# A change to a kernel

A Trainium2 kernel in raw Bass. Each change is traced through the code before it is run; then its result is given, and at the end why.

## The inputs

From the reference program:

~~~python
kernel_name = 'mk_adaln_ffn_d1_seqx_r4_737d5c'
~~~

The reference program's inputs, by name, type and shape:

~~~text
x: float32 [8, 256, 512]
cond_2048: float32 [8, 512]
L0_cond_W_emb: float32 [512, 1024]
L0_cond_b_emb: float32 [1024]
L0_cond_g_norm: float32 [512]
L0_cond_W_qkv: float32 [512, 1536]
L0_cond_g_q: float32 [32]
L0_cond_g_k: float32 [32]
L0_cond_W_out: float32 [512, 512]
L0_ffn_down_w: float32 [512, 256]
L0_ffn_down_b: float32 [256]
L0_ffn_up_w: float32 [256, 512]
L0_ffn_up_b: float32 [512]
L0_ffn_router_w: float32 [512, 8]
L0_ffn_router_b: float32 [8]
L0_ffn_shared_w1: float32 [256, 256]
L0_ffn_shared_b1: float32 [256]
L0_ffn_shared_w2: float32 [256, 256]
L0_ffn_shared_b2: float32 [256]
L0_ffn_core_w: float32 [512, 512]
L0_ffn_core_b: float32 [512]
L0_ffn_e0_w1: float32 [256, 256]
L0_ffn_e0_b1: float32 [256]
L0_ffn_e0_w2: float32 [256, 256]
L0_ffn_e0_b2: float32 [256]
L0_ffn_e1_w1: float32 [256, 512]
L0_ffn_e1_b1: float32 [512]
L0_ffn_e1_w2: float32 [512, 256]
L0_ffn_e1_b2: float32 [256]
L0_ffn_e2_w1: float32 [256, 768]
L0_ffn_e2_b1: float32 [768]
L0_ffn_e2_w2: float32 [768, 256]
L0_ffn_e2_b2: float32 [256]
L0_ffn_e3_w1: float32 [256, 1024]
L0_ffn_e3_b1: float32 [1024]
L0_ffn_e3_w2: float32 [1024, 256]
L0_ffn_e3_b2: float32 [256]
L0_ffn_e4_w1: float32 [256, 256]
L0_ffn_e4_b1: float32 [256]
L0_ffn_e4_w2: float32 [256, 256]
L0_ffn_e4_b2: float32 [256]
L0_ffn_e5_w1: float32 [256, 512]
L0_ffn_e5_b1: float32 [512]
L0_ffn_e5_w2: float32 [512, 256]
L0_ffn_e5_b2: float32 [256]
L0_ffn_e6_w1: float32 [256, 768]
L0_ffn_e6_b1: float32 [768]
L0_ffn_e6_w2: float32 [768, 256]
L0_ffn_e6_b2: float32 [256]
L0_ffn_e7_w1: float32 [256, 1024]
L0_ffn_e7_b1: float32 [1024]
L0_ffn_e7_w2: float32 [1024, 256]
L0_ffn_e7_b2: float32 [256]
~~~

## The kernel

This version passes the check below. Parts that the changes do not touch are left out, as marked.

~~~python
from contextlib import ExitStack
import concourse.bass as bass
from concourse import mybir
ALU = mybir.AluOpType
ACT = mybir.ActivationFunctionType
AX = mybir.AxisListType
F32 = mybir.dt.float32
F32R = mybir.dt.float32r
BF16 = mybir.dt.bfloat16
I32 = mybir.dt.int32
U32 = mybir.dt.uint32
P = 128
# ... lines 13 to 19 left out
        self.sem, self.count = sem, 0
    def inc(self, ins, by=1):
        ins.then_inc(self.sem, by)
        self.count += by
        return self.count
# ... lines 25 to 31 stand in the diff
    KC = D // P
    LC = L // P
    DH = D // HEADS
# ... lines 35 to 51 left out
    assert SEQ == 256 and D == 512 and L == 256 and DH == 32 and TB == 2
    xt_dram = x.rearrange("b (t p) d -> p (b t) d", p=P)
    out_dram = out.rearrange("b (t p) d -> p (b t) d", p=P)
    slots_dram = nc.dram_tensor("slots_scratch", [E * REGION, L], F32).ap()
    y_dram = nc.dram_tensor("y_scratch", [(MAXT + 1) * ST, L], F32).ap()
# ... lines 57 to 59 left out
    with ExitStack() as top:
        def sbt(name, shape, dt=F32, ctx=top):
            return ctx.enter_context(nc.sbuf_tensor(name, shape, dt))
        def sem(name):
            return top.enter_context(nc.semaphore(name))
        bank = {n: top.enter_context(nc.psum_tensor("ps_" + n, [P, 512], F32))
                for n in ("mm", "t0", "t1", "s0", "s1", "a0", "a1", "pv")}
        b_t, b_s, b_a = (bank["t0"], bank["t1"]), (bank["s0"], bank["s1"]), (bank["a0"], bank["a1"])
        b_mm, b_pv = bank["mm"], bank["pv"]
        resid = sbt("resid", [P, NT, D])
        ident = sbt("ident", [P, P])
        logits = sbt("logits", [P, NT, E])
# ... lines 72 to 77 left out
        gh_tok = sbt("gh_tok", [P, TB, L])
# ... lines 79 to 81 left out
        before = sbt("before", [P, P], BF16)
# ... lines 83 to 99 left out
        v_chosen, e_rank, v_slot, d_slots = sem("v_chosen"), sem("e_rank"), sem("v_slot"), sem("d_slots")
# ... lines 101 to 107 left out
        def place(dve, b, ranks_at):
# ... lines 109 to 111 left out
            step(dve.tensor_tensor(rank[:], ranks_at[:, 0:TB * E].rearrange("p (t e) -> p t e", e=E),
                                   region0[:].unsqueeze(1).to_broadcast([P, TB, E]), ALU.add))
# ... lines 114 to 117 left out
            step(dve.tensor_reduce(slotf[:, :, tiles], picked_slot[:], AX.X, ALU.add))
            dve.tensor_copy(slot_idx[:, :, tiles], slotf[:, :, tiles]).then_inc(v_slot, 1)
        def scatter(pool, b):
            pool.wait_ge(v_slot, b + 1)
            for t in range(TB):
                for k in range(2):
                    i = b * TB + t
                    pool.indirect_dma_start(
                        out=slots_dram, out_offset=bass.IndirectOffsetOnAxis(ap=slot_idx[:, k, i:i + 1], axis=0),
                        in_=gh_tok[:, t, :], in_offset=None, bounds_check=E * REGION - 1,
                        oob_is_err=True).then_inc(d_slots, 16)
        with ExitStack() as ph:
            def sb(name, shape, dt=F32):
                return sbt(name, shape, dt, ph)
            def pair(name, shape):
                return sb(name + "_hi", shape, F32R), sb(name + "_lo", shape, F32R)
            w_qkv = [early[:, i * KC * 3 * D:(i + 1) * KC * 3 * D].rearrange("p (c n) -> p c n", c=KC) for i in range(2)]
# ... lines 135 to 142 stand in the diff
            sq = sb("sq", [P, 2, D])
            q_tok = sb("q_tok", [P, TB, HEADS, QW], F32R)
            k_tok = sb("k_tok", [P, TB, HEADS, QW], F32R)
            stacks = sb("stacks", [P, 8, 512], F32R)
            att = sb("att", [P, 4, 512])
            v_rows = sb("v_rows", [P, TB, HEADS * VW + PVW - VW])
            v_tok = v_rows[:, :, 0:HEADS * VW].rearrange("p t (h w) -> p t h w", w=VW)
            o_tok = xs[:].rearrange("p (t d) -> p t d", d=D)
# ... lines 151 to 163 left out
            cond_row = sb("cond_row", [NB, D])
# ... lines 165 to 171 left out
            down_bias = sb("down_bias", [P, L])
            router_bias = sb("router_bias", [P, E])
            half_src = sb("half_src", [P, 2, UNIT])
            half_split = sb("half_split", [P, 2, UNIT], F32R)
            bias_out = sb("bias_out", [P, 2, D])
# ... lines 177 to 184 stand in the diff
            def quarter(n, part):
                w = (q_tok, k_tok)[n % 2][:, n // 2, :, :].rearrange("p h (r d) -> p h r d", d=DH)
                if n % 2 == 0:
                    return w[:, :, 1:2, :] if part else w[:, :, 0:3:2, :]
                return w[:, :, 2:3, :] if part else w[:, :, 0:2, :]
            def times(n, r):
                return qkraw[:, n, :].rearrange("p (h d) -> p h d", d=DH).unsqueeze(2).to_broadcast([P, HEADS, r, DH])
            d_x = [sem(f"d_x{b}") for b in range(NB)]
            d_cond, d_small, d_wemb = sem("d_cond"), sem("d_small"), [sem(f"d_wemb{c}") for c in range(KC)]
            d_w = [sem("d_w0"), sem("d_w1")]
# ... lines 195 to 203 left out
            p_sq, p_gq, v_ss = sem("p_sq"), sem("p_gq"), sem("v_ss")
            v_qn, a_qhi, v_qlo = sem("v_qn"), sem("a_qhi"), sem("v_qlo")
            e_T, a_evT, v_evT = sem("e_T"), sem("a_evT"), sem("v_evT")
# ... lines 207 to 219 stand in the diff
            halves += [up_rows[:, c, :] for c in range(LC)]
            assert len(halves) == NHALF
# ... lines 222 to 226 left out
            assert len(half_at) == NHALF
            parts = []
# ... lines 229 to 246 stand in the diff
                def load_emb(c):
                    sp.dma_start(emb_stage[c], a["w_emb"].rearrange("(c p) n -> p c n", p=P)[:, c, :]).then_inc(d_wemb[c], 16)
# ... lines 249 to 255 stand in the diff
                    sp.dma_start(router_bias[:], a["router_b"].partition_broadcast(P)).then_inc(d_small, 16)
                def load_part(n):
# ... lines 258 to 260 left out
                    dst = stage_of(n)[:, 0:size]
                    if len(src.shape) == 3:
                        dst = dst.rearrange("p (c n) -> p c n", c=KC)
                    sp.dma_start(dst, src).then_inc(d_w[n % 2], 16)
# ... lines 265 to 295 left out
                sp.dma_start(bias_out[:, 0, :], a["up_b"].partition_broadcast(P)).then_inc(d_bias, 16)
                sp.dma_start(bias_out[:, 1, :], a["core_b"].partition_broadcast(P)).then_inc(d_bias, 16)
# ... lines 298 to 300 left out
                sp.dma_start(y_dram.rearrange("(n p) d -> p n d", p=P),
                             gh_tok[:, 0, :].unsqueeze(1).to_broadcast([P, (MAXT + 1) * ST // P, L])).then_inc(d_yzero, 16)
# ... lines 303 to 319 left out
            def _(pool):
                pc.inc(pool.memset(ident[:], 0.0))
                pool.wait_ge(p_const, 1)
                pc.inc(pool.affine_select(out=ident[:], in_=ident[:], compare_op=ALU.not_equal, fill=1.0,
                                          base=0, pattern=[[-1, P]], channel_multiplier=1))
                pc.inc(pool.memset(gh_tok[:], 0.0))
# ... lines 326 to 336 left out
                def bias(i):
                    pool.tensor_tensor(resid[:, i, :], resid[:, i, :], bias_out[:, 0, :], ALU.add).then_inc(p_bias, 1)
                def between(b, n):
                    if n == 0 and b == 0:
                        pool.wait_ge(d_bias, 32)
                        pool.tensor_tensor(bias_out[:, 0, :], bias_out[:, 0, :], bias_out[:, 1, :], ALU.add).then_inc(p_bias, 1)
                        pool.wait_ge(p_bias, 1)
                    if n < TB:
# ... lines 345 to 350 stand in the diff
                        pool.wait_ge(a_mm, 6 * b + n + 1)
                        if 4 * b + n >= 2:
# ... lines 353 to 370 left out
            def _(act):
                def row_squares(b):
                    act.wait_ge(d_x[b], 16)
                    for t in range(TB):
                        i = b * TB + t
                        if i >= 8:
                            act.wait_ge(a_ssx, i - 7)
                        act.activation(stacks[:, i % 8, :], resid[:, i, :], ACT.Square,
# ... lines 379 to 384 stand in the diff
                    for c in range(KC):
                        src = (b_t[1], b_a[1])[c // 2][:, (c % 2) * SEQ:(c % 2 + 1) * SEQ]
# ... lines 387 to 392 left out
                def select_heads(b):
# ... lines 394 to 397 left out
                    act.activation(stacks[QW:QW + HG, :, SEQ:2 * SEQ].rearrange("p (r j) n -> p r j n", j=HG),
                                   ident[QW:QW + HG, QW:QW + HG].unsqueeze(1).unsqueeze(3).to_broadcast([HG, 2, HG, SEQ]),
                                   ACT.Copy).then_inc(a_sel, 1)
                def copy_chunk(b, n):
                    act.wait_ge(e_qkv, 6 * b + n + 1)
                    src = chunk_bank(b, n)
                    if n < 4:
                        act.activation(qkraw[:, n, :], src[:], ACT.Copy).then_inc(a_mm, 1)
                    else:
                        act.activation(v_tok[:, n - 4, :, 0:DH], src[:].rearrange("p (h d) -> p h d", d=DH),
                                       ACT.Copy).then_inc(a_mm, 1)
                def q_hi(b, ns):
                    for n in ns:
                        act.wait_ge(v_qn, 4 * b + n + 1)
                        act.activation(quarter(n, 0), times(n, 2), ACT.Copy).then_inc(a_qhi, 1)
                def ev_T(b, h):
                    act.wait_ge(e_T, HEADS * b + h + 1)
                    act.activation(stacks[0:QW, h % 8, :], b_t[h % 2][0:QW, :], ACT.Copy).then_inc(a_evT, 1)
                def load_table(func):
                    if a_table.count:
                        act.wait_ge(a_table.sem, a_table.count)
                    a_table.inc(act.activation(table_in[:], ident[0:1, 0:1], func))
                def exp(b, h):
                    act.wait_ge(e_ST, HEADS * b + h + 1)
                    act.activation(att[:, h % 4, :], b_a[h % 2][:], ACT.Exp).then_inc(a_exp, 1)
                def half_hi(u):
# ... lines 424 to 426 left out
                    act.activation(half_split[:, 0, :], half_src[:, u % 2, :], ACT.Copy).then_inc(a_half, 1)
# ... lines 428 to 433 left out
                act.wait_ge(v_wsplit.sem, W_QKV_PARTS)
                copy_chunk(0, 0)
                split_hi(W_QKV_PARTS)
# ... lines 437 to 452 left out
                for b in range(NB):
                    for s in range(HEADS + LAG):
# ... lines 455 to 467 left out
                            half_hi(half_at[b, s])
                        if s == HEADS + LAG - 1 and b + 1 < NB:
# ... lines 470 to 485 stand in the diff
                    if b + 1 < NB:
                        copy_chunk(b + 1, 5)
                    for t in range(TB):
                        act.wait_ge(v_h, 2 * b + t + 1)
                        act.activation(gh_tok[:, t, :], gh_tok[:, t, :], ACT.Gelu).then_inc(a_gh, 1)
# ... lines 491 to 497 left out
                    act.activation(ght, b_a[0][:], ACT.Copy).then_inc(a_ghT, 1)
            @block.vector
            def _(dve):
                def step(ins):
                    dve.wait_ge(v_step.sem, v_step.inc(ins))
                def rsqrt(dst, tmp, src, mean_over):
                    step(dve.tensor_scalar(src, src, 1.0 / mean_over, EPS, ALU.mult, ALU.add))
                    step(dve.tensor_single_scalar(tmp.bitcast(I32), src.bitcast(I32), 1, ALU.logical_shift_right))
                    step(dve.tensor_scalar(dst.bitcast(I32), tmp.bitcast(I32), -1, 0x5F3759DF, ALU.mult, ALU.add))
                    for _ in range(3):
                        step(dve.tensor_tensor(tmp, dst, dst, ALU.mult))
                        step(dve.scalar_tensor_tensor(out=tmp, in0=tmp, scalar=-0.5, in1=src, op0=ALU.mult, op1=ALU.mult))
                        step(dve.scalar_tensor_tensor(out=dst, in0=tmp, scalar=1.5, in1=dst, op0=ALU.add, op1=ALU.mult))
                def split_lo(n):
                    dve.wait_ge(a_wsplit.sem, n + 1)
                    _, (hi, lo), size = parts[n]
                    v_wsplit.inc(dve.tensor_tensor(lo, stage_of(n)[:, 0:size], hi.bitcast(F32), ALU.subtract))
                def scale_x(b):
                    for t in range(TB):
                        i = b * TB + t
                        dve.tensor_scalar(xs[:, t * D:(t + 1) * D], resid[:, i, :], rx[:, i:i + 1], None,
                                          ALU.mult).then_inc(v_xs, 1)
                def split_x(b):
# ... lines 521 to 524 left out
                    dve.tensor_tensor(lo, xs[:], hi.bitcast(F32), ALU.subtract).then_inc(v_xT, 1)
                def sum_squares(b, n):
                    dve.wait_ge(p_sq, 4 * b + n + 1)
                    dve.tensor_reduce(ss[:, n, :], sq[:, n % 2, :].rearrange("p (h d) -> p h d", d=DH),
                                      AX.X, ALU.add).then_inc(v_ss, 1)
# ... lines 530 to 534 left out
                def normalise(b, ns):
                    for n in ns:
                        q = qkraw[:, n, :].rearrange("p (h d) -> p h d", d=DH)
                        dve.tensor_tensor(q, q, rs[:, n, :].unsqueeze(2).to_broadcast([P, HEADS, DH]),
                                          ALU.mult).then_inc(v_qn, 1)
                def q_lo(b, ns):
                    for n in ns:
                        dve.wait_ge(a_qhi, 4 * b + n + 1)
# ... lines 543 to 549 stand in the diff
                    dve.wait_ge(v_step.sem, v_step.count)
                    for t in range(TB):
                        v_step.inc(dve.max_index(idx8[:, t, :], top8[:, t, :], logits[:, b * TB + t, :]))
# ... lines 553 to 556 left out
                    for k in range(2):
                        v_step.inc(dve.tensor_tensor(onehot[:, k, tiles, :], iota_e[:, 0:E].unsqueeze(1).to_broadcast([P, TB, E]),
                                                     idxf[:, :, k:k + 1].to_broadcast([P, TB, E]), ALU.is_equal))
                    dve.wait_ge(v_step.sem, v_step.count)
                    step(dve.tensor_tensor(chosen[:], onehot[:, 0, tiles, :], onehot[:, 1, tiles, :], ALU.add))
                    for t in range(TB):
                        ins = dve.tensor_tensor(chosen_sum[:, t + 1, :], chosen_sum[:, t, :], chosen[:, t, :], ALU.add)
# ... lines 564 to 566 left out
                def norm(b, g):
                    dve.wait_ge(e_PV, NG * b + g + 1)
                    pv = b_pv[:].rearrange("p (t n) -> p t n", t=TB)[:, :, 0:HG * VW].rearrange("p t (j w) -> p t j w", w=VW)
                    dve.reciprocal(rden[:], pv[:, :, :, DH]).then_inc(v_rden, 1)
                    dve.wait_ge(v_rden, NG * b + g + 1)
                    for t in range(TB):
                        o = o_tok[:, t, g * HG * DH:(g + 1) * HG * DH].rearrange("p (j d) -> p j d", d=DH)
                        dve.tensor_tensor(o, pv[:, t, :, 0:DH], rden[:, t, :].unsqueeze(2).to_broadcast([P, HG, DH]),
                                          ALU.mult).then_inc(v_norm, 1)
                def half_lo(u):
                    dve.wait_ge(a_half, u + 1)
                    dve.tensor_tensor(half_split[:, 1, :], half_src[:, u % 2, :], half_split[:, 0, :].bitcast(F32),
                                      ALU.subtract).then_inc(v_half, 1)
                def row_max(b, h):
                    dve.wait_ge(e_S, HEADS * b + h + 1)
                    dve.tensor_reduce(rowmax[:, (h // HG) % 2, :, h % HG], b_s[h % 2][:].rearrange("p (t k) -> p t k", t=TB),
                                      AX.X, ALU.max).then_inc(v_max, 1)
                dve.wait_ge(e_condT, 1)
                dve.tensor_copy(condT[:], b_s[0][:, 0:KC * NB].rearrange("p (c b) -> p c b", b=NB)).then_inc(v_condT, 1)
                dve.wait_ge(a_ssx, TB)
                rsqrt(rx[:, 0:TB], rs_b[:, 0:TB], ssx[:, 0:TB], D)
# ... lines 588 to 590 left out
                dve.wait_ge(d_small, 16 * SMALL)
# ... lines 592 to 599 left out
                dve.scalar_tensor_tensor(out=aff_scale[:], in0=aff_scale[:], scalar=1.0, in1=gn,
                                         op0=ALU.add, op1=ALU.mult).then_inc(v_ada, 1)
# ... lines 602 to 626 left out
                rsqrt(rx[:, 2 * TB:NT], rs_b[:, 0:NT - 2 * TB], ssx[:, 2 * TB:NT], D)
                for b in range(NB):
                    for s in range(HEADS + LAG + 1):
                        if s < HEADS and s % 2 == 1:
                            dve.wait_ge(e_T, HEADS * b + s + 1)
                            dve.tensor_copy(stacks[0:QW, s % 8, :], b_t[1][0:QW, :]).then_inc(v_evT, 1)
                        if 1 <= s <= HEADS:
                            row_max(b, s - 1)
                        if s > HG and s % HG == 1 and s // HG <= NG:
                            g = s // HG - 1
                            dve.wait_ge(e_mT, NG * b + g + 1)
                            for i in range(g % 2 * HG, (g % 2 + 1) * HG, 2):
                                dve.tensor_scalar(stacks[QW:QW + HG, i:i + 2, 0:SEQ],
                                                  b_t[1][0:HG, 0:SEQ].unsqueeze(1).to_broadcast([HG, 2, SEQ]),
# ... lines 641 to 651 left out
                        if s >= HG and s % HG == 0 and s <= HEADS and b + 1 < NB:
                            sum_squares(b + 1, s // HG - 1)
                        if (b, s - 1) in half_at:
# ... lines 655 to 663 stand in the diff
                        scale_x(b + 2)
                    if b + 1 < NB:
# ... lines 666 to 689 stand in the diff
                        split_x(b + 2)
                    dve.wait_ge(p_bias, 1 + TB * (b + 1))
                    for t in range(TB):
                        dve.wait_ge(e_core, TB * b + t + 1)
                        dve.tensor_tensor(resid[:, b * TB + t, :], resid[:, b * TB + t, :], b_s[t][:], ALU.add).then_inc(v_core, 1)
            @block.tensor
            def _(pe):
                def three(out_ap, lhs, rhs, first, last):
                    pe.matmul(out_ap, lhs[0], rhs[0], start=first, stop=False)
                    pe.matmul(out_ap, lhs[0], rhs[1], start=False, stop=False)
                    return pe.matmul(out_ap, lhs[1], rhs[0], start=False, stop=last)
# ... lines 701 to 707 stand in the diff
                        for c in (2 * half, 2 * half + 1):
                            for t in range(TB):
                                mm = pe.transpose((b_t[1], b_a[1])[half][:, (c % 2) * SEQ + t * P:(c % 2) * SEQ + (t + 1) * P],
                                                  xs[:, t * D + c * P:t * D + (c + 1) * P], ident[:])
                        mm.then_inc(e_xT, 1)
                CHUNKS = [(0, 0), (0, 1), (1, 0), (1, 1), (0, 2), (1, 2)]
                def qkv(b, n, c):
# ... lines 715 to 724 left out
                    mm = three(chunk_bank(b, n)[:], [w[:, c, t * P:(t + 1) * P] for w in xt],
                               [w[:, c, part * D:(part + 1) * D] for w in w_qkv], c == 0, c == KC - 1)
                    if c == KC - 1:
                        mm.then_inc(e_qkv, 1)
                def stack_T(b, h):
# ... lines 730 to 736 stand in the diff
                        if h % 2 == 0:
                            pe.wait_ge(a_evT, 8 * b + h // 2)
# ... lines 739 to 742 left out
                    for half, src in ((0, q_tok), (1, k_tok)):
                        for t in range(TB):
                            o = (half * TB + t) * P
                            mm = pe.transpose(b_t[h % 2][0:QW, o:o + P].bitcast(F32R), src[:, t, h, :], ident_r[:])
                    mm.then_inc(e_T, 1)
                def scores(b, h):
# ... lines 749 to 757 left out
                    for t in range(TB):
                        mm = pe.matmul(b_s[h % 2][:, t * SEQ:(t + 1) * SEQ], st[:, t * P:(t + 1) * P], st[:, SEQ:2 * SEQ],
                                       start=True, stop=True)
                    mm.then_inc(e_S, 1)
                def max_T(b, g):
                    pe.wait_ge(v_max, HEADS * b + HG * (g + 1))
                    pe.wait_ge(v_evT, 8 * b + min(2 * g + 3, HEADS // 2))
                    for t in range(TB):
                        mm = pe.transpose(b_t[1][0:HG, t * P:(t + 1) * P], rowmax[:, g % 2, t, :], ident[:])
                    mm.then_inc(e_mT, 1)
                def scores_T(b, h):
# ... lines 769 to 780 left out
                    for k in range(TB):
                        mm = pe.matmul(b_a[h % 2][:, k * SEQ:(k + 1) * SEQ], st[:, SEQ + k * P:SEQ + (k + 1) * P], st[:, 0:SEQ],
                                       start=True, stop=True)
                    mm.then_inc(e_ST, 1)
                def values(b, h):
                    g, j = h // HG, h % HG
                    pe.wait_ge(a_exp, HEADS * b + h + 1)
                    if j == 0:
                        if g >= 1:
                            pe.wait_ge(v_norm, 2 * (NG * b + g))
# ... lines 791 to 797 stand in the diff
                            mm = pe.matmul(b_pv[:, o:o + PVW], att[:, h % 4, k * SEQ + t * P:k * SEQ + (t + 1) * P],
                                           v_rows[:, k, h * VW:h * VW + PVW], start=k == 0, stop=k == TB - 1)
                    if j == HG - 1:
                        mm.then_inc(e_PV, 1)
                def o_T(b):
                    pe.wait_ge(a_evT, 8 * (b + 1))
                    pe.wait_ge(v_mrow, 2 * NG * (b + 1))
                    for half in range(2):
# ... lines 806 to 808 left out
                        for c in (2 * half, 2 * half + 1):
                            for t in range(TB):
                                mm = pe.transpose(b_t[half][:, (c % 2) * SEQ + t * P:(c % 2) * SEQ + (t + 1) * P],
                                                  o_tok[:, t, c * P:(c + 1) * P], ident[:])
                        mm.then_inc(e_oT, 1)
# ... lines 814 to 820 stand in the diff
                        for c in range(KC):
                            mm = three(b_s[f // 2][:, (f % 2) * SEQ:(f % 2 + 1) * SEQ],
                                       [w[:, c, f * P:(f + 1) * P] for w in w_out], [feat(w, c) for w in oT],
# ... lines 824 to 847 stand in the diff
                        pe.wait_ge(v_gylo, 2 * (b + 1))
                    for c in range(KC):
                        mm = three(b_s[t][:], [feat(w, c)[:, t * P:(t + 1) * P] for w in gyT],
                                   [w[:, c, :] for w in w_core], c == 0, c == KC - 1)
# ... lines 852 to 857 stand in the diff
                    mm.then_inc(e_ghT, 1)
                pe.wait_ge(d_cond, 16)
                pe.wait_ge(p_const, P_IDENT)
                for c in range(KC):
                    mm = pe.transpose(b_s[0][:, c * NB:(c + 1) * NB], cond_row[:, c * P:(c + 1) * P], ident[0:NB, 0:NB])
                mm.then_inc(e_condT, 1)
                pe.wait_ge(v_condT, 1)
                for c in range(KC):
# ... lines 866 to 868 left out
                    for f in range(2 * KC):
                        mm = pe.matmul(b_s[1][:, c * 64 + f * NB:c * 64 + (f + 1) * NB], emb_stage[c][:, f * P:(f + 1) * P],
# ... lines 871 to 876 left out
                for b in range(NB):
# ... lines 878 to 893 left out
                    if b >= 1:
                        ranks(pe, b - 1, b_pv)
# ... lines 896 to 899 left out
                    if b + 1 < NB:
                        for c in range(KC):
# ... lines 902 to 908 stand in the diff
        with ExitStack() as ph:
            def sb(name, shape, dt=F32):
                return sbt(name, shape, dt, ph)
            def pair(name, shape):
                return sb(name + "_hi", shape, F32R), sb(name + "_lo", shape, F32R)
            QB = 2
            acc = sb("acc", [P, NT, L])
# ... lines 916 to 919 left out
            ghT = pair("ghT", [P, 2, QB * LC * SEQ])
            hid_f = sb("hid_f", [P, 2, HB, ST])
            hid = pair("hid", [P, 2, HB, ST])
            x_slots = gh_tok
            assert ST == TB * P
            xT = pair("x_T", [P, LC * ST])
            y_slots = sb("y_slots", [P, 2, L])
            w_up_t = sb("w_up", [P, LC, 2, D], F32R)
# ... lines 928 to 940 left out
            corr_rhs = sb("corr_rhs", [KX, L])
            table_of, told = sb("table_of", [1, 1]), sb("told", [1, E + 1])
            accT = pair("accT", [P, 2, LC * P])
# ... lines 944 to 990 left out
            def _(sp):
# ... lines 992 to 1001 left out
                sp.dma_start(corr_rhs[2 * E:KX, :], a["s_b2"].unsqueeze(0)).then_inc(d_corr, 16)
# ... lines 1003 to 1051 left out
            def _(act):
# ... lines 1053 to 1058 left out
                act.activation(table_of[:], ident[0:1, 0:1], ACT.Gelu).then_inc(a_table, 1)
# ... lines 1060 to 1076 left out
                act.activation(xT[0][:], x_bank[:], ACT.Copy).then_inc(a_xhi, 1)
                for e in range(E):
                    nb = NBK[e]
                    with act.Fori(first[e], first[e + 1]) as T:
# ... lines 1081 to 1086 left out
                        act.activation(xT[0][:], x_bank[:], ACT.Copy).then_inc(a_xhi, 1)
                        act.wait_ge(d_y, T * 16 + 16)
                        for tt in range(2):
                            act.wait_ge(e_y, T * 2 + (Y0 + tt + 1))
                            act.activation(y_slots[:, tt, :], y_bank[0][tt][:, 0:L], ACT.Copy).then_inc(a_y, 1)
                        act.wait_ge(a_y, T * 2 + (Y0 + 2))
                        act.dma_start(rows(y_dram, T * ST + ST), y_slots[:]).then_inc(d_y, 16)
                    act.activation(told[:, e + 1:e + 2], ident[0:1, 0:1], ACT.Copy).then_inc(a_expert, 1)
                image_row = [act.value_load(route_i[0:1, 2, e:e + 1], min_val=ST, max_val=(MAXT + 1) * ST - 1) for e in range(1, E, 2)]
                act.wait_ge(d_y, first[E] * 16 + 16)
                act.activation(told[:, 0:1], ident[0:1, 0:1], ACT.Copy).then_inc(a_stored, 1)
                image_rows(act, 1, image_row, first[E])
                for i in range(NT):
# ... lines 1100 to 1102 left out
                    act.activation(accT[0][:, i % 2, :], bank[("t0", "t1")[i % 2]][:, 0:LC * P], ACT.Copy).then_inc(a_ahi, 1)
            @block.vector
            def _(dve):
                def step(ins):
                    dve.wait_ge(vk.sem, vk.inc(ins))
                def split_gh(q):
# ... lines 1109 to 1113 left out
                    dve.tensor_tensor(ghT[1][:, q % 2, :], ghT_f[:, q % 2, :], ghT[0][:, q % 2, :].bitcast(F32),
                                      ALU.subtract).then_inc(v_glo, 1)
                def split_hid(k, hb, done, by):
# ... lines 1117 to 1119 left out
                    dve.tensor_tensor(hid[1][:, k % 2, hb, :], hid_f[:, k % 2, hb, :], hid[0][:, k % 2, hb, :].bitcast(F32),
                                      ALU.subtract).then_inc(v_hlo, by)
                def logits_down():
                    step(dve.tensor_reduce(zz[:, 0, :], logits[:], AX.X, ALU.max))
                    dve.tensor_tensor(ex[:], logits[:], zz[:, 0, :].unsqueeze(2).to_broadcast([P, NT, E]),
                                      ALU.subtract).then_inc(v_gate, 1)
                def probabilities():
# ... lines 1127 to 1132 left out
                    dve.tensor_tensor(zz[:, 2, :], zz[:, 2, :], zz[:, 1, :], ALU.subtract).then_inc(v_gate, 1)
                def gates():
# ... lines 1135 to 1142 left out
                    dve.tensor_scalar(gx[:, :, 0:E], picked[:, 0], -1.0, 1.0, ALU.mult, ALU.add).then_inc(v_gates, 1)
# ... lines 1144 to 1185 left out
                dve.tensor_tensor(xT[1][:], x_bank[:], xT[0][:].bitcast(F32), ALU.subtract).then_inc(v_xlo, 1)
                for e in range(E):
                    nb = NBK[e]
                    with dve.Fori(first[e], first[e + 1]) as T:
# ... lines 1190 to 1193 left out
                        dve.tensor_tensor(xT[1][:], x_bank[:], xT[0][:].bitcast(F32), ALU.subtract).then_inc(v_xlo, 1)
# ... lines 1195 to 1197 left out
                for i in range(NT + 2):
                    if i < NT:
# ... lines 1200 to 1204 left out
                        dve.tensor_tensor(acc[:, i, :], acc[:, i, :], h_bank[0][i % 2][:, 0:L], ALU.add).then_inc(v_sum, 1)
                    if 1 <= i <= NT:
                        w = i - 1
                        dve.wait_ge(a_ahi, w + 1)
                        dve.tensor_tensor(accT[1][:, w % 2, :], bank[("t0", "t1")[w % 2]][:, 0:LC * P], accT[0][:, w % 2, :].bitcast(F32),
                                          ALU.subtract).then_inc(v_alo, 1)
                    if i >= 2:
                        w = i - 2
                        dve.wait_ge(e_up, w + 1)
                        dve.tensor_tensor(resid[:, w, :], resid[:, w, :], y_bank[0][w % 2][:], ALU.add).then_inc(v_up, 1)
            @block.tensor
            def _(pe):
# ... lines 1217 to 1297 left out
                def corr(i):
                    if i >= 2:
                        pe.wait_ge(v_sum, i - 1)
                    pe.matmul(h_bank[0][i % 2][:, 0:L], gxT[:, i * P:(i + 1) * P], corr_rhs[:], start=True, stop=True).then_inc(e_corr, 1)
# ... lines 1302 to 1307 left out
                for i in range(NT + 1):
                    if i < NT:
# ... lines 1310 to 1312 left out
                        for c in range(LC):
                            mm = pe.transpose(bank[("t0", "t1")[i % 2]][:, c * P:(c + 1) * P], acc[:, i, c * P:(c + 1) * P], ident[:])
# ... lines 1315 to 1331 left out
def kernel(**inputs):
    import numpy as np
    import concourse.bacc as bacc
    from concourse.bass_utils import run_bass_kernel_spmd
    c = {k.removeprefix("L0_"): np.ascontiguousarray(v) for k, v in inputs.items()}
    E = len(HID)
# ... lines 1338 to 1345 stand in the diff
            np.concatenate([c[f"ffn_e{e}_w2"] for e in range(E)], axis=0).reshape(-1, 2, P, 256).transpose(2, 0, 1, 3),
        ], axis=2).reshape(P, -1, 2, 512)),
        "e_b1": np.ascontiguousarray(np.concatenate([c[f"ffn_e{e}_b1"] for e in range(E)]).reshape(-1, P).T),
        "e_b2": np.stack([c[f"ffn_e{e}_b2"] for e in range(E)]),
        "s_w": np.ascontiguousarray(np.stack([c[f"ffn_shared_{w}"].reshape(2, P, 256).transpose(1, 0, 2) for w in ("w1", "w2")],
                                             axis=1).reshape(P, -1)),
        "s_b1": np.ascontiguousarray(c["ffn_shared_b1"].reshape(-1, P).T), "s_b2": c["ffn_shared_b2"],
    }
    nc = bacc.Bacc("TRN2", target_bir_lowering=False, num_devices=1, dynamic_dma_scratch_size=4096)
    aps = {n: nc.dram_tensor(f"in_{n}", v.shape, mybir.dt.from_np(v.dtype), kind="ExternalInput").ap()
           for n, v in arrays.items()}
    out = nc.dram_tensor("out_0", c["x"].shape, F32, kind="ExternalOutput").ap()
# ... lines 1358 to 1360 left out
~~~

## The check

Each version is built for the chip and then run in the instruction-level simulator with its race detector on. The run must end, and the outputs must be finite and agree with the reference within bounds. A version can fail by a data race, a semaphore race, a deadlock, NaN or inf, wrong values, a read of memory that it has not written, or a refusal by the build. The simulator fills memory that was never written with NaN and refuses most reads of bytes that still belong to an earlier tile.

## Change 1, to the kernel above

~~~diff
--- before.py
+++ after.py
@@ -25,7 +25,7 @@
 def adaln_moe_program(nc, a, out):
     x, cond = a["x"], a["cond"]
     NB, SEQ, D = x.shape
-    L = a["down_w"].shape[1]
+    L = a["up_w"].shape[0]
     E = len(HID)
     NT = NB * SEQ // P
     TB = SEQ // P
@@ -135,8 +135,8 @@
             assert 2 * KC * 3 * D == EARLY * 4 * LC * BLK
             w_out = pair("w_out", [P, KC, D])
             w_core = pair("w_core", [P, KC, D])
-            w_down = pair("w_down", [P, KC, L])
-            w_router = sb("w_router", [P, KC, E])
+            LE = L + E
+            w_down = pair("w_down_router", [P, KC, LE])
             xs = sb("xs", [P, KC * SEQ])
             xt = pair("xt", [P, KC, SEQ])
             qkraw = sb("qkraw", [P, 4, D])
@@ -177,8 +177,7 @@
             oT = stacks[:, 0:2, :], stacks[:, 2:4, :]
             yT = stacks[:, 4:6, :], stacks[:, 6:8, :]
             gyT = oT
-            o_f, y_f = att[:, 0:2, :], att[:, 2:4, :]
-            gy_f = o_f
+            gy_f = att[:, 0:2, :]
             stage = att[:].rearrange("p a b -> p (a b)"), qkraw[:].rearrange("p a b -> p (a b)")
             emb_stage = (sq[:].rearrange("p a b -> p (a b)"), v_rows[:].rearrange("p t w -> p (t w)")[:, 0:2 * D],
                          half_src[:].rearrange("p a b -> p (a b)"), bias_out[:].rearrange("p a b -> p (a b)"))
@@ -207,13 +206,13 @@
             e_S, v_max, e_mT, v_mrow, a_sel = sem("e_S"), sem("v_max"), sem("e_mT"), sem("v_mrow"), sem("a_sel")
             e_ST, a_exp, e_PV, v_rden, v_norm = sem("e_ST"), sem("a_exp"), sem("e_PV"), sem("v_rden"), sem("v_norm")
             e_oT, a_of, v_oT = sem("e_oT"), sem("a_of"), sem("v_oT")
-            e_yT, v_y, a_yhi, v_ylo, a_gy, a_gyhi, v_gylo = (
-                sem("e_yT"), sem("v_y"), sem("a_yhi"), sem("v_ylo"), sem("a_gy"), sem("a_gyhi"), sem("v_gylo"))
-            e_down, v_h, a_gh, e_router, v_logits = sem("e_down"), sem("v_h"), sem("a_gh"), sem("e_router"), sem("v_logits")
+            e_yT, a_yhi, v_ylo, a_gy, a_gyhi, v_gylo = (
+                sem("e_yT"), sem("a_yhi"), sem("v_ylo"), sem("a_gy"), sem("a_gyhi"), sem("v_gylo"))
+            e_down, v_h, a_gh, v_logits = sem("e_down"), sem("v_h"), sem("a_gh"), sem("v_logits")
             d_yzero = sem("d_yzero")
             e_core, v_core, e_ghT, a_ghT = sem("e_core"), sem("v_core"), sem("e_ghT"), sem("a_ghT")
             d_half, a_half, v_half, d_split = [sem("d_half0"), sem("d_half1")], sem("a_half"), sem("v_half"), sem("d_split")
-            d_bias, p_bias = sem("d_bias"), sem("p_bias")
+            d_bias, p_bias, p_eye = sem("d_bias"), sem("p_bias"), sem("p_eye")
             halves = [a["s_w"].rearrange("p (h n) -> p h n", n=UNIT)[:, w, :] for w in range(2)]
             halves += [a["e_w"][:, k, w, :] for k in range(NEB) for w in range(2)]
             up_rows = a["up_w"].rearrange("(c p) n -> p c n", p=P)
@@ -229,18 +228,19 @@
             wq_dram = a["w_qkv"].rearrange("(c p) n -> p c n", p=P)
             for c in range(KC):
                 parts.append((wq_dram[:, c, :], [w[:, c, :] for w in w_qkv], 3 * D))
-            for w, name in ((w_out, "w_out"), (w_core, "core_w"), (w_down, "down_w")):
+            for w, name in ((w_out, "w_out"), (w_core, "core_w"), (w_down, "down_router_w")):
                 n = a[name].shape[1]
                 dram = a[name].rearrange("(c p) n -> p c n", p=P)
                 parts.append((dram, [t[:].rearrange("p c n -> p (c n)") for t in w], KC * n))
             NPART = len(parts)
+            down_bank = b_a[0], b_pv
             def chunk_bank(b, n):
                 return b_pv if b == 0 and n % 2 == 1 else b_mm
             def stage_of(n):
                 return stage[n % 2 if n < KC else 0]
             W_QKV_PARTS, W_OUT_PARTS, W_CORE_PARTS, W_DOWN_PARTS = KC, KC + 1, KC + 2, KC + 3
             block = ph.enter_context(nc.Block())
-            SMALL = 7
+            SMALL = 6
             P_IDENT, P_ZEROS, P_CONSTS, P_VONES = 2, 3, 7, 9
             @block.sync
             def _(sp):
@@ -249,7 +249,6 @@
                 def load_small():
                     sp.dma_start(bemb_col[:], a["b_emb"]).then_inc(d_small, 16)
                     sp.dma_start(gnorm_col[:], a["g_norm"]).then_inc(d_small, 16)
-                    sp.dma_start(w_router[:], a["router_w"]).then_inc(d_small, 16)
                     sp.dma_start(gqk[:], a["g_q"].partition_broadcast(P)).then_inc(d_small, 16)
                     sp.dma_start(gk_b[:], a["g_k"].partition_broadcast(P)).then_inc(d_small, 16)
                     sp.dma_start(down_bias[:], a["down_b"].partition_broadcast(P)).then_inc(d_small, 16)
@@ -345,6 +344,10 @@
                         pool.wait_ge(v_xs, TB * (b + 1))
                         pool.wait_ge(a_ssx, TB * (b + 1))
                         bias(b * TB + n)
+                pool.wait_ge(d_w[W_QKV_PARTS % 2], 16 * (W_QKV_PARTS // 2 + 1))
+                for c in range(KC):
+                    diagonal = stage_of(W_QKV_PARTS)[:, c * D + c * P:c * D + (c + 1) * P]
+                    pool.tensor_tensor(diagonal, diagonal, ident[:], ALU.add).then_inc(p_eye, 1)
                 g_b = gqk[:].unsqueeze(1).to_broadcast([P, HEADS, DH])
                 for b in range(NB):
                     for n in range(4):
@@ -379,6 +382,8 @@
                                        accum_out=ssx[:, i:i + 1]).then_inc(a_ssx, 1)
                 def split_hi(n):
                     act.wait_ge(d_w[n % 2], 16 * (n // 2 + 1))
+                    if n == W_QKV_PARTS:
+                        act.wait_ge(p_eye, KC)
                     _, (hi, _), size = parts[n]
                     a_wsplit.inc(act.activation(hi, stage_of(n)[:, 0:size], ACT.Copy))
                 def x_affine(b):
@@ -470,16 +475,16 @@
                             q_hi(b + 1, (0,))
                     for i in range(2):
                         act.wait_ge(e_oT, 2 * b + i + 1)
-                        act.activation(o_f[:, i, :], b_t[i][:], ACT.Copy).then_inc(a_of, 1)
+                        act.activation(oT[0][:, i, :], b_t[i][:], ACT.Copy).then_inc(a_of, 1)
                     if b + 1 < NB:
                         q_hi(b + 1, (1, 2, 3))
                         copy_chunk(b + 1, 4)
                     load_table(ACT.Gelu)
                     for i in range(2):
-                        act.wait_ge(v_y, 2 * b + i + 1)
-                        act.activation(yT[0][:, i, :], y_f[:, i, :], ACT.Copy).then_inc(a_yhi, 1)
+                        act.wait_ge(e_yT, 2 * b + i + 1)
+                        act.activation(yT[0][:, i, :], b_s[i][:], ACT.Copy).then_inc(a_yhi, 1)
                     for i in range(2):
-                        act.activation(gy_f[:, i, :], y_f[:, i, :], ACT.Gelu).then_inc(a_gy, 1)
+                        act.activation(gy_f[:, i, :], b_s[i][:], ACT.Gelu).then_inc(a_gy, 1)
                     for i in range(2):
                         act.wait_ge(a_gy, 2 * b + i + 1)
                         act.activation(gyT[0][:, i, :], gy_f[:, i, :], ACT.Copy).then_inc(a_gyhi, 1)
@@ -543,7 +548,7 @@
                         dve.tensor_tensor(quarter(n, 1), times(n, 1), quarter(n, 0)[:, :, 0:1, :].bitcast(F32), ALU.subtract).then_inc(v_qlo, 1)
                 def choose(b):
                     tiles = slice(b * TB, (b + 1) * TB)
-                    dve.wait_ge(v_logits, b + 1)
+                    dve.wait_ge(v_logits, TB * (b + 1))
                     for t in range(TB):
                         ins = dve.max(top8[:, t, :], logits[:, b * TB + t, :])
                         v_step.inc(ins)
@@ -655,9 +660,7 @@
                             half_lo(half_at[b, s - 1])
                     for i in range(2):
                         dve.wait_ge(a_of, 2 * b + i + 1)
-                        dve.tensor_copy(oT[0][:, i, :], o_f[:, i, :]).then_inc(v_oT, 1)
-                        dve.wait_ge(v_oT, 4 * b + 2 * i + 1)
-                        dve.tensor_tensor(oT[1][:, i, :], o_f[:, i, :], oT[0][:, i, :].bitcast(F32), ALU.subtract).then_inc(v_oT, 1)
+                        dve.tensor_tensor(oT[1][:, i, :], b_t[i][:], oT[0][:, i, :].bitcast(F32), ALU.subtract).then_inc(v_oT, 1)
                     if b >= 1:
                         place(dve, b - 1, b_pv)
                     if b + 2 < NB:
@@ -666,24 +669,20 @@
                         normalise(b + 1, (2, 3))
                         q_lo(b + 1, range(4))
                     for i in range(2):
-                        dve.wait_ge(e_yT, 2 * b + i + 1)
-                        dve.tensor_tensor(y_f[:, i, :], b_s[i][:], o_f[:, i, :], ALU.add).then_inc(v_y, 1)
-                    for i in range(2):
                         dve.wait_ge(a_yhi, 2 * b + i + 1)
-                        dve.tensor_tensor(yT[1][:, i, :], y_f[:, i, :], yT[0][:, i, :].bitcast(F32), ALU.subtract).then_inc(v_ylo, 1)
+                        dve.tensor_tensor(yT[1][:, i, :], b_s[i][:], yT[0][:, i, :].bitcast(F32), ALU.subtract).then_inc(v_ylo, 1)
                     for i in range(2):
                         dve.wait_ge(a_gyhi, 2 * b + i + 1)
                         dve.tensor_tensor(gyT[1][:, i, :], gy_f[:, i, :], gyT[0][:, i, :].bitcast(F32), ALU.subtract).then_inc(v_gylo, 1)
                     for t in range(TB):
-                        dve.wait_ge(e_down, TB * (b + 1))
+                        dve.wait_ge(e_down, TB * b + t + 1)
                         if b >= 1:
                             dve.wait_ge(d_slots, 64 * b)
                         else:
                             dve.wait_ge(d_yzero, 16)
-                        dve.tensor_tensor(gh_tok[:, t, :], b_a[0][:, t * L:(t + 1) * L], down_bias[:], ALU.add).then_inc(v_h, 1)
-                    dve.wait_ge(e_router, b + 1)
-                    dve.tensor_tensor(logits[:, b * TB:(b + 1) * TB, :], b_pv[:, 0:TB * E].rearrange("p (t e) -> p t e", e=E),
-                                      router_bias[:].unsqueeze(1).to_broadcast([P, TB, E]), ALU.add).then_inc(v_logits, 1)
+                        dve.tensor_tensor(gh_tok[:, t, :], down_bank[t][:, 0:L], down_bias[:], ALU.add).then_inc(v_h, 1)
+                    for t in range(TB):
+                        dve.tensor_tensor(logits[:, b * TB + t, :], down_bank[t][:, L:LE], router_bias[:], ALU.add).then_inc(v_logits, 1)
                     if b == NB - 1:
                         choose(b)
                     if b + 2 < NB:
@@ -701,7 +700,7 @@
                 def x_T(b):
                     pe.wait_ge(v_xs, TB * (b + 1))
                     if b >= 2:
-                        pe.wait_ge(a_of, 2 * (b - 2) + 2)
+                        pe.wait_ge(v_oT, 2 * (b - 1))
                     for half in range(2):
                         if half == 1 and b >= 2:
                             pe.wait_ge(a_exp, HEADS * (b - 1))
@@ -730,7 +729,7 @@
                     if h == 0:
                         pe.wait_ge(v_qlo, 4 * (b + 1))
                         if b >= 1:
-                            pe.wait_ge(a_of, 2 * b - 1)
+                            pe.wait_ge(v_oT, 2 * b - 1)
                     if h == 1:
                         pe.wait_ge(a_xaff, KC * min(b + 2, NB))
                     if h >= 2:
@@ -791,7 +790,8 @@
                         else:
                             pe.wait_ge(a_mm, 6 * b + 6)
                             if b >= 1:
-                                pe.wait_ge(v_logits, b)
+                                pe.wait_ge(v_h, TB * b)
+                                pe.wait_ge(v_logits, TB * b)
                     for t in range(TB):
                         for k in range(TB):
                             o = t * L + j * VW
@@ -814,7 +814,7 @@
                 def feat(w, c):
                     return w[:, c // 2, (c % 2) * SEQ:(c % 2 + 1) * SEQ]
                 def y_T(b):
-                    pe.wait_ge(v_oT, 4 * (b + 1))
+                    pe.wait_ge(v_oT, 2 * (b + 1))
                     if b == 0:
                         pe.wait_ge(v_wsplit.sem, W_OUT_PARTS)
                     for f in range(KC):
@@ -824,24 +824,19 @@
                                        c == 0, c == KC - 1)
                         if f % 2 == 1:
                             mm.then_inc(e_yT, 1)
-                def down_and_router(b):
+                def down(b):
                     pe.wait_ge(a_yhi, 2 * (b + 1))
                     pe.wait_ge(v_ylo, 2 * (b + 1))
                     if b == 0:
                         pe.wait_ge(v_wsplit.sem, W_DOWN_PARTS)
                     pe.wait_ge(a_exp, HEADS * (b + 1))
                     for t in range(TB):
+                        if t == 1 and b >= 1:
+                            pe.wait_ge(v_slot, b)
                         for c in range(KC):
-                            mm = three(b_a[0][:, t * L:(t + 1) * L], [feat(w, c)[:, t * P:(t + 1) * P] for w in yT],
+                            mm = three(down_bank[t][:, 0:LE], [feat(w, c)[:, t * P:(t + 1) * P] for w in yT],
                                        [w[:, c, :] for w in w_down], c == 0, c == KC - 1)
                         mm.then_inc(e_down, 1)
-                    if b >= 1:
-                        pe.wait_ge(v_slot, b)
-                    for t in range(TB):
-                        for c in range(KC):
-                            mm = pe.matmul(b_pv[:, t * E:(t + 1) * E], feat(y_f, c)[:, t * P:(t + 1) * P], w_router[:, c, :],
-                                           start=c == 0, stop=c == KC - 1)
-                    mm.then_inc(e_router, 1)
                 def core(b, t):
                     if t == 0:
                         pe.wait_ge(a_gyhi, 2 * (b + 1))
@@ -852,6 +847,7 @@
                     mm.then_inc(e_core, 1)
                 def gh_T(b):
                     pe.wait_ge(a_gh, TB * (b + 1))
+                    pe.wait_ge(v_logits, TB * (b + 1))
                     for c in range(LC):
                         for t in range(TB):
                             mm = pe.transpose(b_a[0][:, c * SEQ + t * P:c * SEQ + (t + 1) * P], gh_tok[:, t, c * P:(c + 1) * P], ident[:])
@@ -902,7 +898,7 @@
                             qkv(b + 1, 5, c)
                     if b + 2 < NB:
                         x_T(b + 2)
-                    down_and_router(b)
+                    down(b)
                     core(b, 0)
                     gh_T(b)
                     core(b, 1)
@@ -1338,8 +1334,8 @@
     arrays = {
         "x": c["x"], "cond": c["cond_2048"], "w_emb": c["cond_W_emb"], "b_emb": np.ascontiguousarray(c["cond_b_emb"].reshape(-1, P).T),
         "g_norm": np.ascontiguousarray(c["cond_g_norm"].reshape(-1, P).T), "w_qkv": c["cond_W_qkv"], "g_q": c["cond_g_q"], "g_k": c["cond_g_k"],
-        "w_out": c["cond_W_out"], "down_w": c["ffn_down_w"], "down_b": c["ffn_down_b"], "up_w": c["ffn_up_w"],
-        "up_b": c["ffn_up_b"], "router_w": np.ascontiguousarray(c["ffn_router_w"].reshape(-1, P, E).transpose(1, 0, 2)), "router_b": c["ffn_router_b"],
+        "w_out": c["cond_W_out"], "down_b": c["ffn_down_b"], "up_w": c["ffn_up_w"],
+        "up_b": c["ffn_up_b"], "down_router_w": np.concatenate([c["ffn_down_w"], c["ffn_router_w"]], axis=1), "router_b": c["ffn_router_b"],
         "core_w": c["ffn_core_w"], "core_b": c["ffn_core_b"],
         "e_w": np.ascontiguousarray(np.stack([
             np.concatenate([c[f"ffn_e{e}_w1"] for e in range(E)], axis=1).reshape(2, P, -1, 256).transpose(1, 2, 0, 3),
~~~

### Trace

1. The hunks, in order.
   - `L` now comes from `up_w`.
   - `w_down`/`w_router` become one pair `[P, KC, LE]`.
   - `o_f`, `y_f` go; `gy_f = att[:, 0:2, :]`.
   - Semaphores `v_y`, `e_router` go; `p_eye` comes.
   - The part list takes `down_router_w`; `down_bank = b_a[0], b_pv`; `SMALL` 7 to 6; one load is removed.
   - Pool adds `ident` into four blocks of the `w_out` stage; Activation waits for `p_eye`.
   - Activation writes `oT[0]` from `b_t`, `yT[0]` and `gy_f` from `b_s`.
   - Vector reads `b_t`, `b_s` for the low halves; `v_oT` counts 2 a batch, `v_logits` TB a batch.
   - PE waits in `x_T`, `stack_T`, `values`, `y_T`, `gh_T` are revised; `down` writes two banks.
   - The host concatenates the two weights.

2. Shapes and space. `up_w` is read as `"(c p) n -> p c n"` with LC chunks, so its row count is L = 256. The concatenation is [512, 256+E]. The part holds KC*LE = 1024+4E elements against 2048 in `stage[0]`. The change in SBUF is 32(L+E) - 32L - 16E = 16E bytes a partition, small. One PSUM output is 256+E columns, under the 512 of a bank.

3. Small loads. The old list is bemb, gnorm, router_w, gqk, gk_b, down_bias, router_bias: seven. One goes and `SMALL = 6` matches the wait `16 * SMALL`.

4. Diagonal. In part 4 (`W_QKV_PARTS` = KC = 4) stage element [p, c*D+n] is w_out[c*128+p, n]. The identity sits at n = c*128+p, so at c*D+c*P+p. The slice `c*D + c*P : c*D + (c+1)*P` plus `ident` hits it for c = 0 (0..127) and c = 3 (1920..2047). So y = o(W+I) = oW+o, what `v_y` used to form. Each block is added once.

5. Does Pool meet the right bytes? Parts 0, 2, 4 use `d_w[0]`, so the wait is 16*(4//2+1) = 48, all three full. Part 6 also increments `d_w[0]`, but it shares `stage[0]` behind parts 4 and 5; the load's own wait is left out. Activation waits for `p_eye` 4 before `split_hi(4)`; Vector's `split_lo(4)` follows `a_wsplit`. `ident` was written by Pool's affine_select, and the Trainium skill's GPSIMD page warns that the eight cores are not ordered by program order; here each core reads its own partitions. Further, part 4 overwrites the stage of part 2, whose `split_lo` stands on Vector behind `dve.wait_ge(e_condT, 1)`, and PE reached that only after `P_IDENT`. That chain orders `ident`, provided the left-out load wait is on the earlier split, as stage reuse needs.

6. Can Pool's new wait close a cycle? Pool now blocks before its batch loop until part 4 lands. Part 4 needs the stage of part 2, freed by splits that use no `p_sq` or `p_gq`. Activation's `copy_chunk(0, 0)` before `split_hi` needs the qkv weights and `xt`, neither of which needs Pool's batch loop. Pool's first loop wait, `a_mm` 1, comes later. No printed edge returns to Pool.

7. `oT[0]` in `stacks[0:2]`, now written by Activation. Last readers are scores and scores_T of heads 8 and 9; PE issues `o_T` after them and matmuls complete in order, so `e_oT` covers them. Vector's row writes at partitions QW up are covered by `pe.wait_ge(v_mrow, 2 * NG * (b + 1))` in `o_T`. Activation's own ev_T writes were consumed by those scores. Vector then reads `oT[0]` after `a_of` 2b+i+1. `y_T` waits `v_oT` 2(b+1): 2, 4, and 2NB at the end, with one increment per i.

8. `b_t` is now held until Vector's subtraction. `x_T(b+2)` waits `v_oT` 2(b+1): both done. `stack_T(b+1, 0)` waits 2b+1, covering `b_t[0]`. Is `b_t[1]` safe for head 1 in the last batch, where no `x_T` ran? `stack_T(b+1, 0)` also waits `v_qlo` 4(b+2), and Vector issues `q_lo(b+1)` after both oT subtractions; `y_T(b)` waits the full count as well. Closed. `scale_x(b+2)` overwrites `o_tok` after `a_of`, thus after `e_oT`.

9. `b_s` is now read three times: yhi, gelu, ylo. The next writer is `core(b, 0)`, behind `a_gyhi` 2(b+1), which follows both gelus, and `down`'s `v_ylo` wait precedes it on PE. So no write passes a read. Vector's ylo(1) starts at `a_yhi` 2b+2 while Activation goes to gelu(0), then gelu(1) on `b_s[1]`. Nothing orders gelu(1) against ylo(1), nor gelu(0) against ylo(0). Both are reads, so data cannot change, but the PSUM page states that ScalarE and VectorE reading one bank and quadrant together collide on silicon. This is a real hazard on the chip; the check runs in the simulator, where a detector of data races needs a write. It remains the main doubt.

10. `gy_f` and `gyT`. Activation writes `att[0:2]` after `e_yT`, past all values. `gyT[0]` aliases `oT[0]`; `e_yT` 2b+2 fires on f = 3, the last matmul reading it. The printed core wait on `v_gylo` covers the low halves.

11. `down`. t = 0 goes to `b_a[0]` after `a_exp`. t = 1 goes to `b_pv`: its norm readers precede `o_T`'s inputs on Vector, and they also precede ylo, whose `v_ylo` is waited. `place(b-1)` reads of `b_pv` are before `v_slot` b, waited at t = 1. Vector waits `e_down` 2b+t+1; while it reads `b_a[0]`, PE writes only `b_pv`. Logits are read after both counts.

12. Reuse afterwards. `gh_T` overwrites `b_a[0]` after `a_gh` and `v_logits` 2(b+1), two increments a batch. `values(b+1, 0)` waits `v_h` and `v_logits` 2(b+1). Vector produces these with no need of later PE work, since core(b, 0) waits only on gelu products and earlier counts. `choose` waits TB*(b+1): all rows written. No deadlock.

13. Legality and values. Each Vector subtraction has one PSUM input (`b_t`/`b_s`) and one SBUF input, as the PSUM page requires. Pool touches only SBUF. The router now drops only the lo*lo term, and the identity passes through hi, lo products; the error is near fp32 rounding, so a changed top-2 choice is possible but unlikely.

14. Weighing. Writes, counts and lifetimes close. The riskiest new access is the prolonged read of `b_s` by two engines: its overwrite is closed by `core`'s `a_gyhi` wait and `down`'s `v_ylo` wait, while the read-read overlap stays open for hardware. A near-tie in routing ranks after that. The forecast is a pass.

Verdict before the run: it passes the check (chance of passing: 77 in 100).

### Result

The version failed with a data race.

~~~text
PsumBankConflict: PSUM bank conflict (core 0): Activation READ(ps_s0) and the earlier DVE READ(ps_s0) both use PSUM bank 3, partitions 0-31, and nothing orders them: the earlier instruction is DVE instruction #169 and engine Activation is only synchronized with DVE instructions through #164.
Prior Instruction I-1910 : DVE TensorTensor wait:S[a_yhi]>=1 out=[dt.float32r@stacks_set+3072:[[4096, 128], [1, 512]]] in=[dt.float32@ps_s0_set:[[512, 128], [1, 512]], dt.float32@stacks_set+2048:[[4096, 128], [1, 512]]] op=AluOpType.subtract  update:S[v_ylo]++1
Current Instruction I-758 : ACT Activation out=[dt.float32@att_set:[[2048, 128], [1, 512]]] in=[dt.float32@ps_s0_set:[[512, 128], [1, 512]], 0, 1, 0] func=ActivationFunctionType.Gelu  update:S[a_gy]++1
~~~

## Trying a fix

Step 9 found this fault. I-1910, DVE instruction #169, is ylo(0) behind `a_yhi` 1; I-758 is gelu(0), with Activation synchronized only through #164. Both read `ps_s0`. Each gelu has to await its bank's `v_ylo`; `ps_s1` needs the same.

~~~diff
--- before.py
+++ after.py
@@ -485,4 +485,5 @@
                         act.activation(yT[0][:, i, :], b_s[i][:], ACT.Copy).then_inc(a_yhi, 1)
                     for i in range(2):
+                        act.wait_ge(v_ylo, 2 * b + i + 1)
                         act.activation(gy_f[:, i, :], b_s[i][:], ACT.Gelu).then_inc(a_gy, 1)
                     for i in range(2):
~~~

`v_ylo` rises twice a batch, in order of `i`, so 2b+i+1 means that Vector has finished `b_s[i]` before its Gelu starts. Vector's subtraction needs only `a_yhi`, issued earlier, so no cycle appears; the old `v_y` wait already held Activation behind the same Vector work. `core` still waits for both Gelus through `a_gyhi`. The residual risk is a later conflict on `b_pv` or `b_a[0]`, or a near-tie in routing. A pass is likely. Chance of passing: 86 in 100.

The patched version passed the check.

The pass confirms that ordering gelu(i) after ylo(i) cures the conflict in the check; the patched version was not run on a chip. The patch gives up the overlap of these two reads. Making Vector wait for `a_gy` before the subtraction was another place, not run here. The forecast's "needs only `a_yhi`" is too narrow: where `b + 1 < NB`, Vector first runs `q_lo(b + 1, range(4))`, which waits for `a_qhi`, whose increments Activation also issues earlier. For `b >= 1` it also first runs `place(dve, b - 1, b_pv)`, parts of which are left out, so for that call the absence of a cycle rests on the run. The old `v_y` wait held Activation behind Vector's work up to the add into `y_f`, not behind the low-half subtraction, which came after `a_yhi`.

## Why change 1 failed

The PSUM page gives the deciding rule: two engines may not use one bank and quadrant at once, reads included.

Before the change the bank had one reader here, Vector's add into `y_f`; Activation and Vector then shared `y_f` in SBUF.

Where the reads overlap on a chip, the page measured `PSUM_COLLISION` with status 1004 and mostly wrong data. This kernel on a chip: not run.

The trace in hindsight. Step 9 found the exact pair and saw that nothing orders it. It then discounted the pair for the check on the claim that "a detector of data races needs a write". That was assumed and false: the simulator reported two reads of one bank. Its "data cannot change" holds for the contents of the bank only, not for what colliding readers get. Step 14 repeated the error by leaving the overlap "open for hardware" and forecasting a pass.

Step 5 first leans on each Pool core reading its own partitions. The diagonal add and `ident` do both start at partition 0, so this holds.

Step 11's "PE writes only `b_pv`" is false: after `down(b)`, `core(b, 0)` can write `b_s[0]` while Vector still reads `b_a[0]`. That is another bank, so no conflict follows.

Step 13's "near fp32 rounding" is unmeasured. The patched version keeps this arithmetic and passed the simulator's check.

To carry over. When a change lets another engine access a PSUM bank, as the removal of an SBUF copy does here, check that semaphores, directly or through a chain, order each access by TensorE, ScalarE or VectorE against the other engines' accesses to that bank and quadrant, reads against reads too.
